# A change to a kernel

A Trainium2 kernel in raw Bass. Each change is traced through the code before it is run; then its result is given, and at the end why.

## The inputs

From the reference program:

~~~python
kernel_name = 'mk_macaron_d1_jaxref_r2_d80416'
_drawn_inputs = setup_inputs
def setup_inputs(seed: int=0):
    np.random.seed(seed)
    _w = jnp.asarray
    def _L0_attn_setup():
        import jax, jax.numpy as jnp
        import numpy as np
        BSZ, T, D, N, R = (2, 1024, 1024, 16, 128)
        key = jax.random.key(seed)
        ks = jax.random.split(key, 5)
        x = jax.random.normal(ks[0], (BSZ, T, D), dtype=jnp.float32)
        W_xproj = jax.random.normal(ks[1], (R + 2 * N, D), dtype=jnp.float32) * 0.02
        W_dt = jax.random.normal(ks[2], (D, R), dtype=jnp.float32) * 0.02
        b_dt = jnp.exp(jax.random.uniform(ks[3], (D,), minval=np.log(0.001), maxval=np.log(0.1)).astype(jnp.float32))
        A_log = jax.random.normal(ks[4], (D, N), dtype=jnp.float32) * 0.01
        D_param = jnp.ones((D,), dtype=jnp.float32)
        return {'x': x, 'W_xproj': W_xproj, 'W_dt': W_dt, 'b_dt': b_dt, 'A_log': A_log, 'D_param': D_param}
    _L0_attn_in = _L0_attn_setup()
    def _L0_ffn_setup():
        import jax, jax.numpy as jnp
        import numpy as np
        TOPK = 4
        key = jax.random.key(seed)
        k_x, k_a, k_b, k_w, k_bias = jax.random.split(key, 5)
        b, s, h, j, a, r = (4, 1024, 1024, 1024, 64, 16)
        x = jax.random.normal(k_x, (b, s, h), dtype=jnp.float32)
        A = jax.random.normal(k_a, (a, r, h), dtype=jnp.float32) * 0.02
        B = jax.random.normal(k_b, (a, j, r), dtype=jnp.float32) * 0.02
        W = jax.random.normal(k_w, (j, h), dtype=jnp.float32) * 0.02
        bias = jax.random.normal(k_bias, (j,), dtype=jnp.float32) * 0.02
        return {'x': x, 'A': A, 'B': B, 'W': W, 'bias': bias}
    _L0_ffn_in = _L0_ffn_setup()
    _d = {'L0_attn_x': _L0_attn_in['x'], 'L0_attn_W_xproj': _L0_attn_in['W_xproj'], 'L0_attn_W_dt': _L0_attn_in['W_dt'], 'L0_attn_b_dt': _L0_attn_in['b_dt'], 'L0_attn_A_log': _L0_attn_in['A_log'], 'L0_attn_D_param': _L0_attn_in['D_param'], 'L0_ffn_A': _L0_ffn_in['A'], 'L0_ffn_B': _L0_ffn_in['B'], 'L0_ffn_W': _L0_ffn_in['W'], 'L0_ffn_bias': _L0_ffn_in['bias']}
    _x0 = _d['L0_attn_x']
    _d['L0_attn_x'] = jax.random.normal(jax.random.fold_in(jax.random.key(seed), 1), (2, 2048, 1024), dtype=_x0.dtype)
    del _x0
    return _d
def setup_inputs(seed=0):
    import zlib
    import numpy as np
    out = dict(_drawn_inputs(seed))
    spreads = {'L0_attn_D_param': (1.0, 0.2)}
    factors = {'L0_attn_b_dt': 5.578, 'L0_attn_A_log': 8.0, 'L0_ffn_A': 3.11, 'L0_ffn_bias': 3.66}
    for name, (base, spread) in spreads.items():
        noise = np.random.default_rng([zlib.crc32(name.encode()), seed]).standard_normal(out[name].shape)
        drawn = base * np.exp(spread * noise) if base else spread * noise
        out[name] = jnp.asarray(drawn.astype(out[name].dtype))
    for name, factor in factors.items():
        out[name] = (out[name] * factor).astype(out[name].dtype)
    return out
~~~

## The kernel

This version passes the check below. Parts that the changes do not touch are left out, as marked.

~~~python
import concourse.bass as bass
from concourse import mybir
from contextlib import ExitStack
P = 128
NG = 32
TOPK = 4
EPS = 1e-5
X_SCALE = 1024.0
V_SCALE = 2.0 ** -21
NH = 4
NPR = 3
NXT = 3
# ... lines 13 to 18 left out
        self.u, self.kind, self.p, self.h = u, kind, u % 2, u // 2
# ... lines 20 to 23 left out
        self.after = None
        self.f1s, self.f2s, self.z_end = 0, 0, 0
def plan(NF, NCH, KD):
    NSL = NCH * NG + 3
    slot_unit, first = {}, 0
    for u in range(SCAN0, SCAN1):
        last = (u + 1 - SCAN0) * (NCH * NG) // (SCAN1 - SCAN0)
# ... lines 31 to 44 left out
    f1_at = [a.u for a in us if a.kind == 1]
    for n in range(NSL):
        us[slot_unit[n][0]].slots.append(n)
    NTL = NCH * KD
    prev = (0, 0)
    for t in range(NTL):
# ... lines 51 to 54 left out
        if t % KD == 0:
            f = f1_at[4 * (t // KD) + 3]
# ... lines 57 to 60 left out
    for a, b in zip(us, us[1:] + [None]):
        a.after = b
        f1s += a.kind == 1
        f2s += a.kind == 2
# ... lines 65 to 67 left out
def build(nc, x, AT, BT, WT, bias, WxT, WdtT, b_dt, A_log, D_par, out):
    f32, f16, bf16, i32 = mybir.dt.float32, mybir.dt.float16, mybir.dt.bfloat16, mybir.dt.int32
    ALU, ACT, AX = mybir.AluOpType, mybir.ActivationFunctionType, mybir.AxisListType
    RMAX = bass.bass_isa.ReduceOp.max
    BSZ, T, D = x.shape
    KD = D // P
    R16 = 16
    NE = AT.shape[1] // R16
    NS = 16
    NN = 4
    NJ = P // NN
# ... lines 79 to 81 left out
    NF = NTOK // P
    CT = 4 * P
    NCH = NTOK // CT
    CB = NCH // BSZ
    HF = D // 2
    KB = KD // 2
    NGRP = NCH * NG
    x_r = x.rearrange("b t d -> (b t) d")
    out_r = out.rearrange("b t d -> (b t) d")
    x2_d = nc.dram_tensor("x2_scratch", (NTOK, D), f32, kind="Internal").ap()
    xnT_d = nc.dram_tensor("xnT_scratch", (NTOK, D), f32, kind="Internal").ap()
# ... lines 93 to 98 stand in the diff
    dr_u = dr_d.rearrange("(u p) t -> p u t", p=P)
    US = plan(NF, NCH, KD)
    ctx = ExitStack()
    with ctx:
        def sb(name, shape, dt=f32):
            return ctx.enter_context(nc.sbuf_tensor(name, shape, dt))
        def sem(name):
            return ctx.enter_context(nc.semaphore(name))
        wA = sb("wA", [P, 2, KD, D], f16)
        wB = sb("wB", [P, 2, KD, D], f16)
        wW = sb("wW", [P, 2, KD, D], f16)
        wx = sb("wx", [P, KD, NX])
        wdt = sb("wdt", [RX, D])
        mreg = sb("mreg", [P, (4 * NH + 4 * NPR + 8 + NXT + 3) * CT])
        o = 0
        Hr = mreg[:, o:o + 4 * NH * CT].rearrange("p (g s t) -> p g s t", g=NH, s=4); o += 4 * NH * CT
        Dr = mreg[:, o:o + 2 * NPR * CT].rearrange("p (s t) -> p s t", s=2 * NPR); o += 2 * NPR * CT
        Ur = mreg[:, o:o + 2 * NPR * CT].rearrange("p (s t) -> p s t", s=2 * NPR); o += 2 * NPR * CT
        Br = mreg[:, o:o + 4 * CT].rearrange("p (s t) -> p s t", s=4); o += 4 * CT
        Cr = mreg[:, o:o + 4 * CT].rearrange("p (s t) -> p s t", s=4); o += 4 * CT
# ... lines 119 to 125 stand in the diff
        auxs3 = auxs[:, :].rearrange("p (k t) -> p k t", k=KD)
        xT = sb("xT", [P, 2, KD, P], f16)
        sel = sb("sel", [P, D])
        sel3 = sel[:, :].rearrange("p (a r) -> p a r", r=R16)
        un = sel[:, :].bitcast(f16).rearrange("p (c a r) -> p c a r", c=2, r=R16)
# ... lines 131 to 136 stand in the diff
        onesb = sb("onesb", [P, P], bf16)
        idf = sb("idf", [P, P])
        idh = sb("idh", [P, P], f16)
        Em = sb("Em", [P, NJ])
        nA = sb("nA", [P, P])
        hst = sb("hst", [P, P])
        bdt = sb("bdt", [P, KD])
        Dp = sb("Dp", [P, KD])
        n2 = sb("n2", [P, NE + 4])
        n2m = sb("n2m", [P, NE + 4])
# ... lines 147 to 153 stand in the diff
        lnb = {n: {k: sb(f"{n}_{k}", [P, w]) for k, w in
                   (("st", 12), ("mv", 2), ("ve", 1), ("r0", 1), ("t", 1), ("r", 1), ("nm", 1))} for n in ("ln1", "ln2")}
        def pb(name, shape, dt=f32):
            return ctx.enter_context(nc.psum_tensor(name, shape, dt))
        pv = pb("pv", [P, 2, HF])
        po = pb("po", [P, 2, HF])
        pt = pb("pt", [P, HF])
        pA = pb("pA", [P, 2, CT])
        py = pb("py", [P, CT])
        pth = (pt[:, :].bitcast(f16), pv[:, 0, :].bitcast(f16))
        ptn = (pv[:, 0, :], pt[:, :])
        pj = pv[:, 0, :]
# ... lines 166 to 174 stand in the diff
        s_stx = [sem(f"s_stx{n}") for n in range(2)]
        s_stn = sem("s_stn"); s_stp = sem("s_stp"); s_std = sem("s_std")
        s_mv = sem("s_mv"); s_xn = sem("s_xn")
        s_xT = sem("s_xT"); s_xhi = sem("s_xhi"); s_xlo = sem("s_xlo")
        s_vec = sem("s_vec"); s_sq = sem("s_sq"); s_n2 = sem("s_n2"); s_mk = sem("s_mk"); s_gm = sem("s_gm")
        s_u = sem("s_u"); s_uT = sem("s_uT"); s_uc = sem("s_uc")
        s_out = sem("s_out"); s_res = sem("s_res")
        s_mv2 = sem("s_mv2"); s_xn2 = sem("s_xn2")
        s_nT = sem("s_nT"); s_nc = sem("s_nc"); s_pj = sem("s_pj"); s_pc = sem("s_pc")
        s_yT = sem("s_yT"); s_ya = sem("s_ya")
        s_ldr = sem("s_ldr")
        s_ldb = [sem(f"s_ldb{n}") for n in range(4)]; s_ldc = [sem(f"s_ldc{n}") for n in range(4)]
        s_ldt = [sem(f"s_ldt{n}") for n in range(NXT)]; s_sty = [sem(f"s_sty{n}") for n in range(NXT)]
        s_ldd = [sem(f"s_ldd{n}") for n in range(NPR)]; s_ldu = [sem(f"s_ldu{n}") for n in range(NPR)]
        s_z = sem("s_z"); s_l = sem("s_l"); s_du = sem("s_du"); s_dc = sem("s_dc")
        s_dA = sem("s_dA"); s_sc = sem("s_sc"); s_sv = sem("s_sv"); s_bm = sem("s_bm"); s_cm = sem("s_cm")
        s_e = sem("s_e"); s_y = sem("s_y")
        block = ctx.enter_context(nc.Block())
        def column(i):
            return 16 * (i // 16 % KD) + i % 16
        def slot_of(a, n):
            return a.slots[n] if n < len(a.slots) else None
        def blocks_in(a):
            groups = [g for g in a.slots if g < NGRP]
# ... lines 199 to 219 stand in the diff
                if b.kind == 2:
                    row = b.v * P
                    sp.wait_ge(s_out, a.u * 2 + 2)
                    for n in range(NXT):
                        sp.wait_ge(s_sty[n], 16 * len(range(n, (b.v // 4 + 1) * KD, NXT)))
                    src = yT_d[row:row + P, :].rearrange("p (k t) -> p k t", t=P)
                    sp.dma_start(auxy, src).then_inc(s_ldy, 16)
            def load_x(b, a):
                sp.wait_ge(s_stx[b.p], b.h * 16)
                sp.wait_ge(s_xn2, a.f1s - (a.kind == 1))
                row = (b.w if b.kind == 1 else b.v) * P
                sp.dma_start(xin[:, b.p, :], (x_r if b.kind == 1 else x2_d)[row:row + P, :]).then_inc(s_ldx[b.p], 16)
            def pair_of(t, what, h):
                rows = dd_d[(2 * t + what) * P:(2 * t + what + 1) * P, :].rearrange("(j s) t -> j (s t)", s=4)
                return rows[:, 2 * h * CT:2 * (h + 1) * CT].unsqueeze(1).broadcast_to([NJ, NN, 2 * CT])
# ... lines 235 to 246 left out
            def spread_b(q, g):
                sp.wait_ge(s_stp, 32 * (4 * q + 4))
                sp.wait_ge(s_bm, 2 * max(NG * q - 4 + g + 1, 0) if q else 0)
                src = bc_d[NN * g:NN * (g + 1), q * CT:(q + 1) * CT].unsqueeze(0).broadcast_to([NJ, NN, CT])
                sp.dma_start(Br[:, g, :], src).then_inc(s_ldb[g], 16)
            def spread_c(q, g):
                sp.wait_ge(s_stp, 32 * (4 * q + 4))
                sp.wait_ge(s_cm, NG * q - 4 + g + 1 if q else 0)
                src = bc_d[NS + NN * g:NS + NN * (g + 1), q * CT:(q + 1) * CT].unsqueeze(0).broadcast_to([NJ, NN, CT])
                sp.dma_start(Cr[:, g, :], src).then_inc(s_ldc[g], 16)
            def load_ranks(q):
                sp.wait_ge(s_stp, 32 * (4 * q + 4))
                sp.wait_ge(s_z, KD * q)
                sp.dma_start(pieces(drT), dr_u[:, 4 * q:4 * q + 4, :]).then_inc(s_ldr, 16)
            def load_tile(t):
                q, k = t // KD, t % KD
# ... lines 263 to 267 left out
            def store_tile(t):
                q, k = t // KD, t % KD
                sp.wait_ge(s_y, t + 1)
                sp.dma_start(yT_u[:, 4 * q:4 * q + 4, k, :], pieces(xt[:, t % NXT, :])).then_inc(s_sty[t % NXT], 16)
            def slot(a, n):
                G = slot_of(a, n)
# ... lines 274 to 289 left out
            def unit(l, a, b):
                late = l if l and l.kind == 1 else None
# ... lines 292 to 296 left out
                if late:
                    sp.wait_ge(s_nc, late.w * 2 + 2)
                    sp.dma_start(xnT_d[late.w * P:(late.w + 1) * P, :], auxs[:, :]).then_inc(s_stn, 16)
# ... lines 300 to 317 left out
                dst = (x2_d if a.kind == 1 else out_r)[(a.w if a.kind == 1 else a.v) * P:, :][0:P, :]
                sp.dma_start(dst, xin[:, a.p, :]).then_inc(s_stx[a.p], 16)
# ... lines 320 to 323 left out
            for l, a in zip([None] + US, US):
# ... lines 325 to 328 left out
        def _(pool):
            pool.memset(idf[:, :], 0.0).then_inc(s_idz, 1)
            pool.memset(idh[:, :], 0.0).then_inc(s_idz, 1)
            pool.wait_ge(s_idz, 2)
            for m in (idf, idh):
# ... lines 334 to 342 stand in the diff
                pool.wait_ge(s_ldb[g], 16 * (G // NG + 1))
                b = Br[:, g, :].unsqueeze(1)
                pair = [(2 * t + h) % NPR for h in range(2)]
                if g in (1, 2) and pair[0] < pair[1]:
                    u = Ur[:, 2 * pair[0]:2 * pair[0] + 4, :]
                    pool.tensor_tensor(Hr[:, G % NH, :, :], u, b.broadcast_to([P, 4, CT]), ALU.mult).then_inc(s_bm, 2)
                    return
                for h in range(2):
                    pool.wait_ge(s_ldu[pair[h]], 16 * ((2 * t + h) // NPR + 1))
                    u = Ur[:, 2 * pair[h]:2 * pair[h] + 2, :]
                    pool.tensor_tensor(Hr[:, G % NH, 2 * h:2 * h + 2, :], u, b.broadcast_to([P, 2, CT]),
                                       ALU.mult).then_inc(s_bm, 1)
            def times_c(G):
                g = G % 4
                pool.wait_ge(s_sv, G + 1)
# ... lines 358 to 363 stand in the diff
                if G + 2 < NGRP:
                    times_b(G + 2)
                times_c(G)
        @block.tensor
        def _(pe):
            pe.wait_ge(s_id, 3)
            def blocks(dst, src, sem_done, idt):
                for k in range(KB):
                    last = nc.tensor.transpose(dst[:, k * P:(k + 1) * P], src(k), idt)
                last.then_inc(sem_done, 1)
            def product(dst, lhs, w, nb, third, first, stop):
                if third < 2:
                    for k in range(third * KB, (third + 1) * KB):
                        for wb in range(2):
                            last = nc.tensor.matmul(dst, lhs[:, 0, k, :], w[:, wb, k, nb * HF:(nb + 1) * HF],
                                                    start=(first and k == 0 and wb == 0), stop=False)
                else:
                    for k in range(KD):
                        last = nc.tensor.matmul(dst, lhs[:, 1, k, :], w[:, 0, k, nb * HF:(nb + 1) * HF],
                                                start=False, stop=(stop and k == KD - 1))
                return last
            def norm_blocks(b, half):
                if half == 0:
                    pe.wait_ge(s_xn, b.u + 1)
                pe.wait_ge(s_uc, max(b.u * 2 - half, 0))
                blocks(ptn[half], lambda k: xn[:, (half * KB + k) * P:(half * KB + k + 1) * P], s_xT, idf[:, :])
            def y_blocks(b, half):
                if half == 0:
                    pe.wait_ge(s_ldy, b.v * 16 + 16)
# ... lines 393 to 398 stand in the diff
                    pe.wait_ge(s_xlo, b.u * 2 + (1 if third == 0 else 2))
                last = product(pv[:, nb, :], xT, wA, nb, third, True, True)
# ... lines 401 to 406 stand in the diff
                product(po[:, nb, :], xT, wW, nb, third, False, False)
            def routed_blocks(a, part):
                pe.wait_ge(s_u, a.u * 2 + 1 + part)
                for k in range(KD):
# ... lines 411 to 416 stand in the diff
                if third == 2:
                    last.then_inc(s_out, 1)
            def scan_blocks(l, half):
                if half == 0:
                    pe.wait_ge(s_xn2, l.w + 1)
                else:
# ... lines 423 to 428 stand in the diff
                    for k in range(KD):
                        last = nc.tensor.matmul(pj[:, n * P:(n + 1) * P], wx[:, k, col:col + P], auxs3[:, k, :],
                                                start=(k == 0), stop=(k == KD - 1))
                last.then_inc(s_pj, 1)
            def z(a, pos):
# ... lines 434 to 436 left out
                q, k = t // KD, t % KD
# ... lines 438 to 442 left out
            def states(a, n):
                G = slot_of(a, n)
# ... lines 445 to 451 left out
                for s in range(4):
                    last = nc.tensor.matmul(py[32 * s:32 * s + 32, :], Em[:, :], Hr[:, G % NH, s, :],
                                            start=(g == 0), stop=(g == 3), tile_position=(0, 32 * s))
                last.then_inc(s_e, 1)
            def unit(l, a, b):
                late = l if l and l.kind == 1 else None
                y = b if b and b.kind == 2 else None
# ... lines 459 to 501 left out
                if b:
                    experts(b, 0, 0)
                if b:
                    experts(b, 0, 1)
                if b:
                    experts(b, 0, 2)
                if b:
                    pe.wait_ge(s_dc, a.z_end)
                    experts(b, 1, 0)
                if b:
                    experts(b, 1, 1)
# ... lines 513 to 540 stand in the diff
                nc.scalar.activation(t["ve"][:, :], t["mv"][:, 1:2], ACT.Identity, bias=cst[:, 0:1])
                nc.scalar.activation(t["nm"][:, :], t["mv"][:, 0:1], ACT.Identity, scale=-1.0)
                act.drain()
                nc.scalar.activation(t["r0"][:, :], t["r0"][:, :], ACT.Exp, scale=-0.5)
                act.drain()
                nc.scalar.activation(t["t"][:, :], t["ve"][:, :], ACT.Identity, scale=t["r0"][:, :])
                act.drain()
                nc.scalar.activation(t["t"][:, :], t["t"][:, :], ACT.Identity, scale=t["r0"][:, :])
                act.drain()
                scale = X_SCALE if scale_col == 1 else 1.0
                nc.scalar.activation(t["t"][:, :], t["t"][:, :], ACT.Identity, scale=-0.5 * scale,
                                     bias=cst[:, scale_col:scale_col + 1])
                act.drain()
                nc.scalar.activation(t["r"][:, :], t["t"][:, :], ACT.Identity, scale=t["r0"][:, :])
                act.drain()
                nc.scalar.activation(t["nm"][:, :], t["nm"][:, :], ACT.Identity, scale=t["r"][:, :])
                act.drain()
# ... lines 558 to 560 left out
            def normed(b, nT):
                act.wait_ge(s_nT, nT)
                nc.scalar.activation(xn[:, :], xin[:, b.p, :], ACT.Identity, scale=lnb["ln1"]["r"][:, :],
                                     bias=lnb["ln1"]["nm"][:, :]).then_inc(s_xn, 1)
            def high(b, half):
                act.wait_ge(s_xT, b.u * 2 + 1 + half)
                nc.scalar.activation(xT[:, 0, half * KB:(half + 1) * KB, :].rearrange("p k t -> p (k t)"), ptn[half],
                                     ACT.Copy).then_inc(s_xhi, 1)
            def squares(b, nb):
                act.wait_ge(s_vec, b.u * 2 + 1 + nb)
                if nb == 0:
                    act.wait_ge(s_uT, b.u * 2)
                nc.scalar.activation(sel[:, nb * HF:(nb + 1) * HF], pv[:, nb, :], ACT.Square).then_inc(s_sq, 1)
            def chosen(a):
                act.wait_ge(s_n2, a.u + 1)
                nc.scalar.activation(mask[:, :], n2m[:, 0:NE], ACT.Relu, scale=-1.0).then_inc(s_mk, 1)
            def routed_copy(a, part, y_done):
                act.wait_ge(s_uT, a.u * 2 + 1 + part)
                if part == 0:
                    act.wait_ge(s_yT, 2 * y_done)
                nc.scalar.activation(uT[:, part, :, :].rearrange("p k t -> p (k t)"), pth[part], ACT.Copy).then_inc(s_uc, 1)
            def normed2(a, xT_done):
# ... lines 583 to 585 left out
                nc.scalar.activation(xn[:, :], xin[:, a.p, :], ACT.Identity, scale=lnb["ln2"]["r"][:, :],
                                     bias=lnb["ln2"]["nm"][:, :]).then_inc(s_xn2, 1)
            def scan_input_copies(l, half):
# ... lines 589 to 591 left out
                nc.scalar.activation(auxs[:, half * HF:(half + 1) * HF], pt[:, :], ACT.Copy).then_inc(s_nc, 1)
            def projection_copies(l):
# ... lines 594 to 597 left out
                act.drain().then_inc(s_pc, 1)
            def magnitudes(a, pos):
# ... lines 600 to 602 left out
                k = t % KD
                act.wait_ge(s_z, t + 1)
                act.wait_ge(s_std, 32 * t)
                nc.scalar.activation(dd[:, 0, :], pz, ACT.Abs, bias=bdt[:, k:k + 1])
                nc.scalar.activation(dd[:, 1, :], pz, ACT.Relu, bias=bdt[:, k:k + 1])
            def softplus(a, pos):
# ... lines 609 to 611 left out
                act.drain()
                nc.scalar.activation(dd[:, 0, :], dd[:, 0, :], ACT.Exp, scale=-1.0)
                act.drain()
                nc.scalar.activation(pz, dd[:, 0, :], ACT.Ln, bias=1.0).then_inc(s_l, 1)
# ... lines 616 to 627 left out
            def decay(i):
# ... lines 629 to 634 left out
                nc.scalar.activation(pA[:, i % 2, :], Dr[:, 2 * (n % NPR) + i % 2, :], ACT.Exp, scale=nA[:, c:c + 1]).then_inc(s_dA, 1)
            def unit(l, a, b):
                late = l if l and l.kind == 1 else None
                first, count = blocks_in(a)
                def decays(lo, hi):
                    for i in range(lo, hi):
                        if count and i < count + 2:
                            decay(first + i)
                if a.u == SCAN0:
# ... lines 644 to 650 stand in the diff
                decays(2, 4)
                if late:
                    scan_input_copies(late, 1)
                decays(4, 5)
                magnitudes(a, 0)
# ... lines 656 to 662 left out
                routed_copy(a, 0, a.f2s + (b is not None and b.kind == 2))
# ... lines 664 to 669 left out
                if b:
                    normed(b, 2 * (a.f1s - (a.kind == 1)))
# ... lines 672 to 688 left out
                if a.kind == 1:
                    normed2(a, a.u * 2 + 4)
                decays(19, 20)
                if b:
                    squares(b, 0)
                decays(20, 22)
            act.wait_ge(s_eps, 1)
            prepare(US[0])
# ... lines 697 to 703 stand in the diff
        def _(dve):
            V = nc.vector
            V.memset(sc[:, :], 0.0)
            V.memset(brow[:, :], 0.0)
            V.memset(n2[:, NE:NE + 4], -1.0)
            V.memset(cst[:, 3:4], 0.0)
# ... lines 710 to 723 stand in the diff
                dve.drain()
                V.reciprocal(sc[:, 9:10], sc[:, 8:9])
# ... lines 726 to 779 stand in the diff
                    V.bn_stats(t["st"][:, 6 * n:6 * n + 6], src[:, n * HF:(n + 1) * HF])
                dve.drain()
                V.bn_aggr(t["mv"][:, :], t["st"][:, :]).then_inc(s_done, 1)
            def add_y(b, half):
                if half == 0:
                    dve.wait_ge(s_ldx[b.p], b.h * 16 + 16)
                dve.wait_ge(s_yT, b.v * 2 + 1 + half)
                dst = xin[:, b.p, half * HF:(half + 1) * HF]
                V.tensor_tensor(dst, pt[:, :], dst, ALU.add).then_inc(s_ya, 1)
            def unit_stats(b):
                if b.kind == 1:
                    dve.wait_ge(s_ldx[b.p], b.h * 16 + 16)
                else:
                    dve.drain()
                dve.wait_ge(s_xn, b.u)
                stats("ln1", xin[:, b.p, :], s_mv)
            def low_part(b, half):
                dve.wait_ge(s_xhi, b.u * 2 + 1 + half)
                hi = xT[:, 0, half * KB:(half + 1) * KB, :].rearrange("p k t -> p (k t)")
                lo = xT[:, 1, half * KB:(half + 1) * KB, :].rearrange("p k t -> p (k t)")
                V.tensor_tensor(lo, ptn[half], hi, ALU.subtract).then_inc(s_xlo, 1)
            def sums(a, nb):
                dve.wait_ge(s_sq, a.u * 2 + 1 + nb)
                V.tensor_reduce(n2[:, nb * NE // 2:(nb + 1) * NE // 2], sel3[:, nb * NE // 2:(nb + 1) * NE // 2, :],
                                AX.X, ALU.add)
            def choose(a):
                sums(a, 1)
                dve.drain()
                V.max(top[:, :], n2[:, 0:NE])
                dve.drain()
                V.memset(top[:, TOPK:8], -1.0)
                dve.drain()
                dve.wait_ge(s_mk, a.u)
                V.match_replace(out=n2m[:, :], in_to_replace=top[:, :], in_values=n2[:, :], imm_value=-1.0).then_inc(s_n2, 1)
            def gather(a):
                mask_b = mask[:, :].unsqueeze(2).broadcast_to([P, NE, R16])
                dve.wait_ge(s_mk, a.u + 1)
                V.tensor_tensor(sel3, pv[:, :, :].rearrange("p b (a r) -> p (b a) r", r=R16), mask_b,
                                ALU.mult).then_inc(s_gm, 1)
                dve.drain()
                V.tensor_reduce(pvs, sel[:, :].rearrange("p (a r) -> p r a", r=R16), AX.X, ALU.add)
                dve.drain()
                V.tensor_scalar(vh0[:, :], pvs, V_SCALE, None, ALU.mult)
                V.scalar_tensor_tensor(un[:, 0, :, :], mask_b, V_SCALE, pvs.unsqueeze(1).broadcast_to([P, NE, R16]),
                                       ALU.mult, ALU.mult).then_inc(s_u, 1)
                dve.drain()
                V.scalar_tensor_tensor(pvl, pvs, V_SCALE, vh0[:, :], ALU.mult, ALU.subtract)
                dve.drain()
                V.tensor_tensor(un[:, 1, :, :], mask_b, pvl.unsqueeze(1).broadcast_to([P, NE, R16]), ALU.mult).then_inc(s_u, 1)
            def result(a, nb):
                dve.wait_ge(s_out, a.u * 2 + 1 + nb)
                dst = xin[:, a.p, nb * HF:(nb + 1) * HF]
                V.scalar_tensor_tensor(dst, po[:, nb, :], sc[:, 3:4], dst, ALU.mult, ALU.add).then_inc(s_res, 1)
            def delta(a, pos):
# ... lines 834 to 837 left out
                V.tensor_tensor(pz, pz, dd[:, 1, :], ALU.add)
                dve.drain()
                dve.wait_ge(s_ldt[t % NXT], 16 * (t // NXT + 1))
                V.tensor_tensor(dd[:, 1, :], pz, xt[:, t % NXT, :], ALU.mult).then_inc(s_du, 1)
            def scan(i):
# ... lines 843 to 849 left out
                V.tensor_tensor_scan(h, pA[:, i % 2, :], h, before, ALU.mult, ALU.add).then_inc(s_sc, 1)
                if s == 3:
                    dve.drain()
                    V.tensor_reduce(hst[:, c - 3:c + 1], Hr[:, G % NH, :, CT - 1:CT], AX.X, ALU.add).then_inc(s_sv, 1)
            def sum_up(a, n):
# ... lines 855 to 859 left out
                V.scalar_tensor_tensor(xt[:, t % NXT, :], xt[:, t % NXT, :], Dp[:, t % KD:t % KD + 1], py[:, :],
                                       ALU.mult, ALU.add).then_inc(s_y, 1)
            def unit(l, a, b):
# ... lines 863 to 873 left out
                if b and b.kind == 2:
                    add_y(b, 0)
                scans(4, 6)
                if b and b.kind == 2:
# ... lines 878 to 893 left out
                delta(a, 2)
                if a.kind == 1:
                    dve.drain()
                    dve.wait_ge(s_xn2, a.w)
                    stats("ln2", xin[:, a.p, :], s_mv2)
# ... lines 899 to 908 stand in the diff
           L0_ffn_A, L0_ffn_B, L0_ffn_W, L0_ffn_bias):
    import numpy as np
    import concourse.bacc as bacc
    from concourse.bass_utils import run_bass_kernel_spmd
    c = np.ascontiguousarray
    x = np.asarray(L0_attn_x)
    D = x.shape[2]
    A, B, W = np.asarray(L0_ffn_A), np.asarray(L0_ffn_B), np.asarray(L0_ffn_W)
    blocks = D // P
    arrays = {
        "x": c(x),
# ... lines 920 to 926 stand in the diff
        "A_log": c(np.asarray(L0_attn_A_log).reshape(blocks, 4, 32, 4, 4).transpose(2, 4, 0, 3, 1).reshape(P, -1)),
        "D_par": c(np.asarray(L0_attn_D_param).reshape(blocks, P).T),
    }
    nc = bacc.Bacc("TRN2", target_bir_lowering=False, num_devices=1, dynamic_dma_scratch_size=1024)
    args = [nc.dram_tensor(n, a.shape, mybir.dt.from_np(a.dtype), kind="ExternalInput").ap() for n, a in arrays.items()]
    out = nc.dram_tensor("out", x.shape, mybir.dt.float32, kind="ExternalOutput").ap()
# ... lines 933 to 935 left out
~~~

## The check

Each version is built for the chip and then run in the instruction-level simulator with its race detector on. The run must end, and the outputs must be finite and agree with the reference within bounds. A version can fail by a data race, a semaphore race, a deadlock, NaN or inf, wrong values, a read of memory that it has not written, or a refusal by the build. The simulator fills memory that was never written with NaN and refuses most reads of bytes that still belong to an earlier tile.

## Change 1, to the kernel above

~~~diff
--- before.py
+++ after.py
@@ -93,6 +93,7 @@
     yT_d = nc.dram_tensor("yT_scratch", (NTOK, D), f32, kind="Internal").ap()
     dr_d = nc.dram_tensor("delta_rank_scratch", (NTOK, P), f32, kind="Internal").ap()
     bc_d = nc.dram_tensor("bc_scratch", (2 * NS, NTOK), f32, kind="Internal").ap()
+    bi_d = nc.dram_tensor("bias_scratch", (3, D), bf16, kind="Internal").ap()
     dd_d = nc.dram_tensor("delta_scratch", (NCH * D * 2, CT), f32, kind="Internal").ap()
     xnT_u = xnT_d.rearrange("(u p) (k t) -> p u k t", p=P, t=P)
     yT_u = yT_d.rearrange("(u p) (k t) -> p u k t", p=P, t=P)
@@ -119,7 +120,12 @@
         xt = mreg[:, o:o + NXT * CT].rearrange("p (s t) -> p s t", s=NXT); o += NXT * CT
         dd = mreg[:, o:o + 2 * CT].rearrange("p (s t) -> p s t", s=2); o += 2 * CT
         drT = mreg[:, o:o + CT]; o += CT
-        stage = [mreg[:, n * KD * D:(n + 1) * KD * D].rearrange("p (k n) -> p k n", k=KD) for n in range(2)]
+        NB5 = 5
+        pieces_of = mreg[:, 0:(2 * KD + NB5) * D].rearrange("p (c n) -> p c n", n=D)
+        stA = pieces_of[:, 0:KD, :]
+        stW = pieces_of[:, KD:2 * KD, :]
+        stB = pieces_of[:, 2 * KD:2 * KD + NB5, :]
+        stB2 = pieces_of[:, 0:KD - NB5, :]
         xin = sb("xin", [P, 2, D])
         xn = sb("xn", [P, D])
         auxs = sb("auxs", [P, D])
@@ -131,6 +137,9 @@
         un2 = sel[:, :].bitcast(f16).rearrange("p (c k q) -> p c k q", c=2, k=KD)
         uT = sb("uT", [P, 2, KD, P], f16)
         auxy = uT[:, :, :, :].rearrange("p c k t -> p (c k t)").bitcast(f32).rearrange("p (k t) -> p k t", k=KD)
+        bia = auxs[:, 0:KD]
+        bir = auxs[:, KD:2 * KD]
+        bi3 = auxs[:, 2 * KD:4 * KD].bitcast(bf16)[:, 0:3 * KD].rearrange("p (r k) -> p r k", r=3)
         drs = auxs[:, 0:P]
         bcs = auxs[:, P:2 * P]
         brow = sb("brow", [P, D], bf16)
@@ -147,7 +156,8 @@
         top = sb("top", [P, 8])
         mask = sb("mask", [P, NE])
         vh0 = sb("vh0", [P, R16], f16)
-        amx = sb("amx", [P, 4])
+        amx = sb("amx", [P, 12])
+        amm = sb("amm", [P, 4])
         amr = sb("amr", [P, 4])
         sc = sb("sc", [P, 16])
         cst = sb("cst", [P, 4])
@@ -166,9 +176,14 @@
         pvs = pv[:, 0, 0:R16]
         pvl = pv[:, 0, R16:2 * R16]
         pz = pv[:, 1, :]
-        s_wld = [sem(f"s_wld{n}") for n in range(3)]
+        s_ldA = [sem(f"s_ldA{n}") for n in range(KD // 2)]
+        s_ldW = [sem(f"s_ldW{n}") for n in range(KD // 2)]
+        s_ldB = [sem(f"s_ldB{n}") for n in range(4)]
+        s_hiA = sem("s_hiA"); s_hiB = sem("s_hiB"); s_hiW = sem("s_hiW"); s_scA = sem("s_scA"); s_scB = sem("s_scB")
+        s_loA = sem("s_loA"); s_loAp = sem("s_loAp"); s_loW = sem("s_loW"); s_loB = sem("s_loB"); s_loBp = sem("s_loBp")
+        s_bld = sem("s_bld"); s_bst = sem("s_bst"); s_bsc = sem("s_bsc")
         s_cst = sem("s_cst"); s_idz = sem("s_idz"); s_id = sem("s_id"); s_amx = sem("s_amx"); s_amr = sem("s_amr")
-        s_scl = sem("s_scl"); s_whi = sem("s_whi"); s_wlo = sem("s_wlo"); s_bp = sem("s_bp"); s_bmv = sem("s_bmv")
+        s_scl = sem("s_scl"); s_bp = sem("s_bp"); s_bmv = sem("s_bmv")
         s_nA = sem("s_nA"); s_set = sem("s_set"); s_eps = sem("s_eps")
         s_ldx = [sem(f"s_ldx{n}") for n in range(2)]
         s_ldy = sem("s_ldy")
@@ -199,21 +214,28 @@
             return (4 * groups[0], 4 * len(groups)) if groups else (0, 0)
         @block.sync
         def _(sp):
-            sp.dma_start(stage[0], AT.rearrange("(k p) n -> p k n", p=P)).then_inc(s_wld[0], 16)
-            sp.dma_start(stage[1], WT.rearrange("(k p) n -> p k n", p=P)).then_inc(s_wld[2], 16)
+            sp.dma_start(xin[:, 0, :], x_r[0:P, :]).then_inc(s_ldx[0], 16)
+            A_r, W_r, B_r = (w.rearrange("(k p) n -> p k n", p=P) for w in (AT, WT, BT))
+            for n in range(KD // 2):
+                sp.dma_start(stA[:, 2 * n:2 * n + 2, :], A_r[:, 2 * n:2 * n + 2, :]).then_inc(s_ldA[n], 16)
+            sp.dma_start(bia, bias).then_inc(s_bld, 16)
+            for n in range(KD // 2):
+                sp.dma_start(stW[:, 2 * n:2 * n + 2, :], W_r[:, 2 * n:2 * n + 2, :]).then_inc(s_ldW[n], 16)
+            for n in range(2):
+                sp.dma_start(stB[:, 2 * n:2 * n + 2, :], B_r[:, 2 * n:2 * n + 2, :]).then_inc(s_ldB[n], 16)
+            sp.dma_start(stB[:, 4:NB5, :], B_r[:, 4:NB5, :]).then_inc(s_ldB[2], 16)
+            sp.wait_ge(s_bp, 1)
+            sp.dma_start(bi_d.rearrange("r (p k) -> p r k", k=KD), bi3).then_inc(s_bst, 16)
+            sp.wait_ge(s_hiA, KD - NB5)
+            sp.wait_ge(s_loA, KD - NB5)
+            sp.dma_start(stB2, B_r[:, NB5:KD, :]).then_inc(s_ldB[3], 16)
             sp.dma_start(bdt[:, :], b_dt).then_inc(s_cst, 16)
             sp.dma_start(Dp[:, :], D_par).then_inc(s_cst, 16)
             sp.dma_start(nA[:, :], A_log).then_inc(s_cst, 16)
             sp.dma_start(wx[:, :, :], WxT.rearrange("(k p) n -> p k n", p=P)).then_inc(s_cst, 16)
             sp.dma_start(wdt[:, :], WdtT).then_inc(s_cst, 16)
-            sp.dma_start(uT[0:1, :, :, :].rearrange("p c k t -> p (c k t)").bitcast(f32), bias).then_inc(s_cst, 16)
-            sp.dma_start(xin[:, 0, :], x_r[0:P, :]).then_inc(s_ldx[0], 16)
-            sp.wait_ge(s_whi, 1)
-            sp.wait_ge(s_wlo, 1)
-            sp.dma_start(stage[0], BT.rearrange("(k p) n -> p k n", p=P)).then_inc(s_wld[1], 16)
-            sp.wait_ge(s_bp, 1)
-            for n in range(2):
-                sp.dma_start(brow[n + 1:n + 2, :], auxs[0:1, n * HF:(n + 1) * HF].bitcast(bf16)).then_inc(s_bmv, 16)
+            sp.wait_ge(s_bst, 16)
+            sp.dma_start(brow[0:3, :], bi_d).then_inc(s_bmv, 16)
             def pieces(a):
                 return a.rearrange("p (u t) -> p u t", t=P)
             def load_y(b, a):
@@ -334,9 +356,11 @@
                 pool.affine_select(out=m[:, :], in_=m[:, :], compare_op=ALU.not_equal, fill=1.0, base=0,
                                    pattern=[[-1, P]], channel_multiplier=1).then_inc(s_id, 1)
             pool.memset(onesb[:, :], 1.0).then_inc(s_id, 1)
-            for n in range(3):
-                pool.wait_ge(s_amx, n + 1)
-                pool.partition_all_reduce(amr[:, n:n + 1], amx[:, n:n + 1], P, RMAX).then_inc(s_amr, 1)
+            def largest(n):
+                pool.wait_ge(s_amx, (1, 3, 2)[n])
+                pool.partition_all_reduce(amr[:, n:n + 1], amm[:, n:n + 1], P, RMAX).then_inc(s_amr, 1)
+            def low(w, k, src):
+                return pool.tensor_tensor(w[:, 1, k, :], src, w[:, 0, k, :], ALU.subtract)
             def times_b(G):
                 t, g = G // 4, G % 4
                 pool.wait_ge(s_e, max(G - NH + 1, 0))
@@ -358,6 +382,15 @@
                 pool.wait_ge(s_ldc[g], 16 * (G // NG + 1))
                 h = Hr[:, G % NH, :, :]
                 pool.tensor_tensor(h, h, Cr[:, g, :].unsqueeze(1).broadcast_to([P, 4, CT]), ALU.mult).then_inc(s_cm, 1)
+            largest(0)
+            for k in range(KD - NB5, KD):
+                pool.wait_ge(s_scA, k + 1 - (KD - NB5))
+                low(wA, k, stA[:, k, :]).then_inc(s_loAp, 1)
+            largest(2)
+            largest(1)
+            for k in range(KB, KD):
+                pool.wait_ge(s_scB, k + 1 - KB)
+                low(wB, k, stB[:, k, :] if k < NB5 else stB2[:, k - NB5, :]).then_inc(s_loBp, 1)
             times_b(0)
             times_b(1)
             for G in range(NGRP):
@@ -393,6 +426,42 @@
                 else:
                     pe.wait_ge(s_ya, b.v * 2 + 1)
                 blocks(pt, lambda k: auxy[:, half * KB + k, :], s_yT, idf[:, :])
+            def first_experts(b):
+                for k in range(KD):
+                    pe.wait_ge(s_hiA, k + 1)
+                    if k == 0:
+                        pe.wait_ge(s_xhi, 2)
+                    for nb in range(2):
+                        nc.tensor.matmul(pv[:, nb, :], xT[:, 0, k, :], wA[:, 0, k, nb * HF:(nb + 1) * HF],
+                                         start=(k == 0), stop=False)
+                pe.wait_ge(s_xlo, 2)
+                for k in range(KD):
+                    for nb in range(2):
+                        nc.tensor.matmul(pv[:, nb, :], xT[:, 1, k, :], wA[:, 0, k, nb * HF:(nb + 1) * HF],
+                                         start=False, stop=False)
+                pe.wait_ge(s_loA, KD - NB5)
+                for nb in range(2):
+                    for k in range(KD):
+                        if k >= KD - NB5:
+                            pe.wait_ge(s_loAp, k + 1 - (KD - NB5))
+                        last = nc.tensor.matmul(pv[:, nb, :], xT[:, 0, k, :], wA[:, 1, k, nb * HF:(nb + 1) * HF],
+                                                start=False, stop=(k == KD - 1))
+                    last.then_inc(s_vec, 1)
+            def first_base(a):
+                pe.wait_ge(s_bsc, 1)
+                for nb in range(2):
+                    nc.tensor.matmul(po[:, nb, :], onesb[:, :], brow[:, nb * HF:(nb + 1) * HF], start=True, stop=False)
+                for k in range(KD):
+                    pe.wait_ge(s_hiW, k + 1)
+                    for part in range(2):
+                        for nb in range(2):
+                            nc.tensor.matmul(po[:, nb, :], xT[:, part, k, :], wW[:, 0, k, nb * HF:(nb + 1) * HF],
+                                             start=False, stop=False)
+                for k in range(KD):
+                    pe.wait_ge(s_loW, k + 1)
+                    for nb in range(2):
+                        nc.tensor.matmul(po[:, nb, :], xT[:, 0, k, :], wW[:, 1, k, nb * HF:(nb + 1) * HF],
+                                         start=False, stop=False)
             def experts(b, nb, third):
                 if nb == 0 and third != 1:
                     pe.wait_ge(s_xhi, b.u * 2 + 2)
@@ -401,6 +470,10 @@
                 if third == 2:
                     last.then_inc(s_vec, 1)
             def base(a, nb, third):
+                if a.u == 0:
+                    if nb == 0 and third == 0:
+                        first_base(a)
+                    return
                 if third == 0:
                     pe.wait_ge(s_res, max(a.u * 2 - 1 + nb, 0))
                     nc.tensor.matmul(po[:, nb, :], onesb[:, :], brow[:, nb * HF:(nb + 1) * HF], start=True, stop=False)
@@ -411,6 +484,12 @@
                     last = nc.tensor.transpose(pth[part][:, k * P:(k + 1) * P], un2[:, part, k, :], idh[:, :])
                 last.then_inc(s_uT, 1)
             def routed(a, nb, third):
+                if a.u == 0 and nb == 0 and third == 0:
+                    pe.wait_ge(s_hiB, KB)
+                    pe.wait_ge(s_loB, KB)
+                elif a.u == 0 and nb == 0 and third == 1:
+                    pe.wait_ge(s_hiB, KD)
+                    pe.wait_ge(s_loBp, KD - KB)
                 if nb == 0 and third != 1:
                     pe.wait_ge(s_uc, a.u * 2 + (1 if third == 0 else 2))
                 last = product(po[:, nb, :], uT, wB, nb, third, False, True)
@@ -423,6 +502,9 @@
                     pe.wait_ge(s_nc, l.w * 2 + 1)
                 blocks(pt, lambda k: xn[:, (half * KB + k) * P:(half * KB + k + 1) * P], s_nT, idf[:, :])
             def scan_products(a, l):
+                if l.w == 0:
+                    pe.wait_ge(s_cst, 16 * 5)
+                    pe.wait_ge(s_set, 1)
                 pe.wait_ge(s_nc, l.w * 2 + 2)
                 pe.wait_ge(s_u, a.u * 2 + 2)
                 for n, col in enumerate((0, NX - P)):
@@ -513,28 +595,18 @@
                 if b:
                     experts(b, 1, 2)
                 states(a, 4)
-            pe.wait_ge(s_cst, 16 * 6)
-            pe.wait_ge(s_wlo, 3)
-            pe.wait_ge(s_whi, 3)
-            pe.wait_ge(s_bmv, 32)
-            pe.wait_ge(s_set, 1)
             norm_blocks(US[0], 0)
             norm_blocks(US[0], 1)
-            for nb in range(2):
-                for third in range(3):
-                    experts(US[0], nb, third)
+            first_experts(US[0])
             for l, a in zip([None] + US, US):
                 unit(l, a, a.after)
         @block.scalar
         def _(act):
             act.preload_act_table_set("natural_log_exp_and_others")
-            for n, (w, st, col) in enumerate(((wA, 0, 0), (wB, 0, 1), (wW, 1, 2))):
-                act.wait_ge(s_scl, 1 if n == 0 else 2)
-                for k in range(KD):
-                    last = nc.scalar.activation(w[:, 0, k, :], stage[st][:, k, :], ACT.Identity, scale=sc[:, col:col + 1])
-                last.then_inc(s_whi, 1)
-            act.wait_ge(s_cst, 16 * 6)
-            nc.scalar.activation(nA[:, :], nA[:, :], ACT.Exp).then_inc(s_nA, 1)
+            def weight(w, k, src, col, s_hi, s_scaled=None):
+                nc.scalar.activation(w[:, 0, k, :], src, ACT.Identity, scale=sc[:, col:col + 1]).then_inc(s_hi, 1)
+                if s_scaled:
+                    nc.scalar.activation(src, src, ACT.Identity, scale=sc[:, col:col + 1]).then_inc(s_scaled, 1)
             def refine(ln, scale_col):
                 t = lnb[ln]
                 nc.scalar.activation(t["r0"][:, :], t["mv"][:, 1:2], ACT.Ln, bias=cst[:, 0:1])
@@ -644,7 +716,8 @@
                     act.wait_ge(s_set, 1)
                     decay(0)
                     decay(1)
-                squares(a, 1)
+                if a.u:
+                    squares(a, 1)
                 chosen(a)
                 if late:
                     scan_input_copies(late, 0)
@@ -697,7 +770,18 @@
             normed(US[0], 0)
             high(US[0], 0)
             high(US[0], 1)
+            act.wait_ge(s_scl, 1)
+            for k in range(KD):
+                weight(wA, k, stA[:, k, :], 0, s_hiA, s_scA if k >= KD - NB5 else None)
+            act.wait_ge(s_scl, 2)
+            for k in range(KD):
+                weight(wW, k, stW[:, k, :], 2, s_hiW)
             squares(US[0], 0)
+            squares(US[0], 1)
+            for k in range(KD):
+                weight(wB, k, stB[:, k, :] if k < NB5 else stB2[:, k - NB5, :], 1, s_hiB, s_scB if k >= KB else None)
+            act.wait_ge(s_cst, 16 * 5)
+            nc.scalar.activation(nA[:, :], nA[:, :], ACT.Exp).then_inc(s_nA, 1)
             for l, a in zip([None] + US, US):
                 unit(l, a, a.after)
         @block.vector
@@ -710,14 +794,16 @@
             V.memset(cst[:, 0:1], EPS)
             V.memset(cst[:, 1:2], 1.5 * X_SCALE)
             V.memset(cst[:, 2:3], 1.5).then_inc(s_eps, 1)
-            order = ((0, 0, 0), (1, 0, 1), (2, 1, 2))
             dve.drain()
-            def largest(n, st, ld):
-                dve.wait_ge(s_wld[ld], 16)
-                V.tensor_reduce(amx[:, n:n + 1], stage[st].rearrange("p k n -> p (k n)"), AX.X, ALU.max,
-                                apply_absolute_value=True).then_inc(s_amx, 1)
+            def largest(n, piece, src, ld):
+                dve.wait_ge(ld, 16)
+                V.tensor_reduce(amx[:, 4 * n + piece:4 * n + piece + 1], src.rearrange("p k n -> p (k n)"), AX.X, ALU.max,
+                                apply_absolute_value=True)
+            def largest_of(n):
+                dve.drain()
+                V.tensor_reduce(amm[:, n:n + 1], amx[:, 4 * n:4 * n + 4], AX.X, ALU.max).then_inc(s_amx, 1)
             def power(n):
-                dve.wait_ge(s_amr, n + 1)
+                dve.wait_ge(s_amr, (1, 3, 2)[n])
                 V.tensor_scalar(sc[:, 8:9].bitcast(i32), amr[:, n:n + 1].bitcast(i32), 0x7F800000, None, ALU.bitwise_and)
                 dve.drain()
                 V.tensor_scalar(sc[:, 8:9], sc[:, 8:9], 2.0 ** -40, 2.0 ** 40, ALU.max, ALU.min)
@@ -726,54 +812,9 @@
                 dve.drain()
                 V.tensor_scalar(sc[:, 4 + n:5 + n], sc[:, 9:10], 2.0 ** 13, None, ALU.mult)
                 dve.drain()
-            def low(w, st, col, n):
-                dve.wait_ge(s_whi, n + 1)
-                for k in range(KD):
-                    last = V.scalar_tensor_tensor(w[:, 1, k, :], stage[st][:, k, :], sc[:, col:col + 1], w[:, 0, k, :],
-                                                  ALU.mult, ALU.subtract)
-                last.then_inc(s_wlo, 1)
-            largest(*order[0])
-            power(0)
-            V.tensor_copy(sc[:, 0:1], sc[:, 4:5]).then_inc(s_scl, 1)
-            low(wA, 0, 0, 0)
-            largest(*order[1])
-            largest(*order[2])
-            power(1)
-            power(2)
-            V.tensor_tensor(sc[:, 10:11], sc[:, 4:5], sc[:, 5:6], ALU.mult)
-            dve.drain()
-            V.tensor_scalar(sc[:, 10:11], sc[:, 10:11], 2.0 ** -7, None, ALU.mult)
-            V.tensor_scalar(sc[:, 11:12], sc[:, 6:7], X_SCALE, None, ALU.mult)
-            dve.drain()
-            V.tensor_tensor(sc[:, 12:13], sc[:, 10:11], sc[:, 11:12], ALU.min)
-            V.reciprocal(sc[:, 13:14], sc[:, 4:5])
-            dve.drain()
-            V.tensor_scalar(sc[:, 1:2], sc[:, 12:13], sc[:, 13:14], 2.0 ** 7, ALU.mult, ALU.mult)
-            V.reciprocal(sc[:, 14:15], sc[:, 12:13])
-            V.tensor_scalar(sc[:, 2:3], sc[:, 12:13], 1.0 / X_SCALE, None, ALU.mult).then_inc(s_scl, 1)
-            dve.drain()
-            V.tensor_scalar(sc[:, 3:4], sc[:, 14:15], 0.5, None, ALU.mult)
-            dve.wait_ge(s_cst, 16 * 6)
-            brw = uT[0:1, :, :, :].rearrange("p c k t -> p (c k t)").bitcast(f32)
-            b2, b3 = (auxs[0:1, n * HF:(n + 1) * HF].bitcast(bf16) for n in range(2))
-            V.tensor_scalar(xn[0:1, :], brw, sc[0:1, 12:13], None, ALU.mult)
-            dve.drain()
-            V.tensor_copy(brow[0:1, :], xn[0:1, :])
-            dve.drain()
-            V.tensor_tensor(xn[0:1, :], xn[0:1, :], brow[0:1, :], ALU.subtract)
-            dve.drain()
-            V.tensor_copy(b2, xn[0:1, :])
-            dve.drain()
-            V.tensor_tensor(xn[0:1, :], xn[0:1, :], b2, ALU.subtract)
-            dve.drain()
-            V.tensor_copy(b3, xn[0:1, :]).then_inc(s_bp, 1)
-            low(wB, 0, 1, 1)
-            low(wW, 1, 2, 2)
-            dve.wait_ge(s_id, 2)
-            V.tensor_reduce(Em[:, :], idf[:, :].rearrange("p (j n) -> p j n", n=NN), AX.X, ALU.add)
-            dve.wait_ge(s_nA, 1)
-            V.tensor_scalar(nA[:, :], nA[:, :], -1.0, None, ALU.mult)
-            dve.drain().then_inc(s_set, 1)
+            def low(w, k, src, col, s_hi):
+                dve.wait_ge(s_hi, k + 1)
+                return V.scalar_tensor_tensor(w[:, 1, k, :], src, sc[:, col:col + 1], w[:, 0, k, :], ALU.mult, ALU.subtract)
             def stats(ln, src, s_done):
                 t = lnb[ln]
                 for n in range(2):
@@ -899,10 +940,65 @@
                 scans(17, 20)
                 if b:
                     sums(b, 0)
+            def combine():
+                V.tensor_tensor(sc[:, 10:11], sc[:, 4:5], sc[:, 5:6], ALU.mult)
+                dve.drain()
+                V.tensor_scalar(sc[:, 10:11], sc[:, 10:11], 2.0 ** -7, None, ALU.mult)
+                V.tensor_scalar(sc[:, 11:12], sc[:, 6:7], X_SCALE, None, ALU.mult)
+                dve.drain()
+                V.tensor_tensor(sc[:, 12:13], sc[:, 10:11], sc[:, 11:12], ALU.min)
+                V.reciprocal(sc[:, 13:14], sc[:, 4:5])
+                dve.drain()
+                V.tensor_scalar(sc[:, 1:2], sc[:, 12:13], sc[:, 13:14], 2.0 ** 7, ALU.mult, ALU.mult)
+                V.reciprocal(sc[:, 14:15], sc[:, 12:13])
+                V.tensor_scalar(sc[:, 2:3], sc[:, 12:13], 1.0 / X_SCALE, None, ALU.mult).then_inc(s_scl, 1)
+                dve.drain()
+                V.tensor_scalar(sc[:, 3:4], sc[:, 14:15], 0.5, None, ALU.mult)
+            def split_bias():
+                dve.wait_ge(s_bld, 16)
+                V.tensor_copy(bi3[:, 0, :], bia)
+                dve.drain()
+                V.tensor_tensor(bir, bia, bi3[:, 0, :], ALU.subtract)
+                dve.drain()
+                V.tensor_copy(bi3[:, 1, :], bir)
+                dve.drain()
+                V.tensor_tensor(bir, bir, bi3[:, 1, :], ALU.subtract)
+                dve.drain()
+                V.tensor_copy(bi3[:, 2, :], bir).then_inc(s_bp, 1)
             unit_stats(US[0])
+            for n in range(KD // 2):
+                largest(0, n, stA[:, 2 * n:2 * n + 2, :], s_ldA[n])
+            largest_of(0)
+            split_bias()
+            power(0)
+            V.tensor_copy(sc[:, 0:1], sc[:, 4:5]).then_inc(s_scl, 1)
             low_part(US[0], 0)
             low_part(US[0], 1)
+            for k in range(KD - NB5):
+                low(wA, k, stA[:, k, :], 0, s_hiA).then_inc(s_loA, 1)
+            for n in range(KD // 2):
+                largest(2, n, stW[:, 2 * n:2 * n + 2, :], s_ldW[n])
+            largest_of(2)
+            for n in range(2):
+                largest(1, n, stB[:, 2 * n:2 * n + 2, :], s_ldB[n])
+            largest(1, 2, stB[:, 4:NB5, :], s_ldB[2])
+            largest(1, 3, stB2, s_ldB[3])
+            largest_of(1)
+            power(2)
+            power(1)
+            combine()
+            dve.wait_ge(s_bmv, 16)
+            V.tensor_scalar(brow[0:3, :], brow[0:3, :], sc[0:3, 12:13], None, ALU.mult).then_inc(s_bsc, 1)
+            for k in range(KD):
+                low(wW, k, stW[:, k, :], 2, s_hiW).then_inc(s_loW, 1)
             sums(US[0], 0)
+            for k in range(KB):
+                low(wB, k, stB[:, k, :], 1, s_hiB).then_inc(s_loB, 1)
+            dve.wait_ge(s_id, 2)
+            V.tensor_reduce(Em[:, :], idf[:, :].rearrange("p (j n) -> p j n", n=NN), AX.X, ALU.add)
+            dve.wait_ge(s_nA, 1)
+            V.tensor_scalar(nA[:, :], nA[:, :], -1.0, None, ALU.mult)
+            dve.drain().then_inc(s_set, 1)
             for l, a in zip([None] + US, US):
                 unit(l, a, a.after)
 def kernel(L0_attn_x, L0_attn_W_xproj, L0_attn_W_dt, L0_attn_b_dt, L0_attn_A_log, L0_attn_D_param,
@@ -920,7 +1016,7 @@
         "AT": c(A.reshape(-1, D).T),
         "BT": c(B.transpose(0, 2, 1).reshape(-1, B.shape[1])),
         "WT": c(W.T),
-        "bias": c(np.asarray(L0_ffn_bias).reshape(1, -1)),
+        "bias": c(np.asarray(L0_ffn_bias).reshape(P, -1)),
         "WxT": c(np.asarray(L0_attn_W_xproj).T),
         "WdtT": c(np.asarray(L0_attn_W_dt).T),
         "b_dt": c(np.asarray(L0_attn_b_dt).reshape(blocks, P).T),
~~~

### Trace

1. The diff in order.
 - `bi_d`: new DRAM scratch (3, D) in bf16.
 - `mreg`: `stage` is replaced by `stA`, `stW`, `stB`, `stB2`.
 - `bia`, `bir`, `bi3` are views in `auxs`. `amx` grows to 12 columns, and `amm` is new.
 - Semaphores: `s_wld`, `s_whi`, `s_wlo` go. `s_ldA/W/B`, `s_hi*`, `s_lo*`, `s_sc*`, `s_bld`, `s_bst`, `s_bsc` come.
 - SP: loads come in pieces, and the bias goes through DRAM into `brow[0:3]`.
 - Pool: `largest` in the order 0, 2, 1, with `low` on the last pieces of A and B.
 - PE: `first_experts`, `first_base`, extra waits in `routed` and `scan_products`; the prologue waits go.
 - ACT: `weight`, a new prologue, and `squares(a, 1)` only when `a.u`.
 - DVE: setup work is interleaved with unit 0. The host reshapes bias to (P, 8).

2. Space in `mreg`. D is 1024, KD 8, CT 512, NB5 5. The pieces need (16 + 5) * 1024 = 21504 columns. `mreg` holds (16 + 12 + 8 + 3 + 3) * 512 = 21504. The views end exactly at the edge. `stA` is 0..8191, `stW` 8192..16383, `stB` 16384..21503, and `stB2` is 0..3071, over `stA` pieces 0 to 2.

3. Does the `stB2` load overwrite A too early? SP waits `s_hiA >= 3` and `s_loA >= 3`. ACT increments `s_hiA` for k = 0, 1, 2 after reading those pieces. DVE does `for k in range(KD - NB5)`, three increments. Pool touches only pieces 3 to 7 of A. The maximum reads precede these on DVE. The overlay is guarded.

4. The maxima. DVE writes `amx` columns 0..3 for A, 8..11 for W and 4..7 for B, four pieces each, so every column is written before its reduction. `largest_of` drains first. `s_amx` goes 1 for A, 2 for W, 3 for B. Pool waits `(1, 3, 2)[n]` in the order 0, 2, 1, thus 1, 2, 3, and `power` uses the same tuple on `s_amr`. The values match.

5. Could the start deadlock? SP waits `s_bp`, which DVE raises in `split_bias` after the A maxima and the bias load, all issued earlier by SP. For `stB2`, DVE must run `low(wA, k, ...)` for k = 0..2, needing ACT's `s_hiA`, needing `s_scl >= 1`, raised before it. Pool reaches `largest(2)` after five `s_scA` increments from ACT, which depend on `s_scl >= 1`. ACT starts W at `s_scl >= 2`; DVE reaches `combine` with no wait on W's high part. No cycle appears in the printed lines.

6. In-place scaling. ACT writes `w[:, 0, k, :]` and then `src` for k = 3..7 of A and k = 4..7 of B. Pool subtracts after `s_scA` 1..5 and `s_scB` 1..4. DVE's `low` covers A's 0..2 and B's 0..3, which are disjoint pieces. The DVE maximum reads come before `s_scl`. The operands are all in SBUF, legal for Pool.

7. Bias. `bi3` has shape [P, 3, 8] in bf16, 24 elements in `auxs` columns 16..27. The DRAM row takes element p * 8 + k, which agrees with `reshape(P, -1)`. SP waits `s_bst` before reading `bi_d` back into rows 0..2, and DVE waits `s_bmv` before scaling. `brow` was zeroed on DVE early; the chain through `s_bp` orders the load after it. PE waits `s_bsc`. Scaling by a power of two keeps the split.

8. PE on unit 0 before experts. `norm_blocks(US[0], 0)` transposes into `ptn[0]` and `norm_blocks(US[0], 1)` into `ptn[1]`, where `ptn = (pv[:, 0, :], pt[:, :])`. So the first half of the transposed input lives in `pv[:, 0, :]`, the same bank the experts accumulate into. Two engines must read it before it is overwritten: ACT in `high(US[0], 0)`, and DVE in `low_part(US[0], 0)`, which does `V.tensor_tensor(lo, ptn[half], hi, ALU.subtract).then_inc(s_xlo, 1)`.

9. What does PE wait for before overwriting that bank? In `first_experts` with k = 0: `pe.wait_ge(s_hiA, k + 1)`, so 1, then `pe.wait_ge(s_xhi, 2)`. Then nb = 0 runs `nc.tensor.matmul(pv[:, nb, :], xT[:, 0, k, :], ..., start=(k == 0), stop=False)`, a write to `pv[:, 0, :]`. `pe.wait_ge(s_xlo, 2)` comes only after all 16 high matmuls. The kept `experts` waits `s_xlo` at 1 for third 0, covering precisely that half.

10. Does another edge cover the DVE read? `s_xhi >= 2` proves ACT's two copies, not the DVE read. `s_hiA >= 1` comes from ACT's first weight piece, behind `act.wait_ge(s_scl, 1)`. DVE raises it with `V.tensor_copy(sc[:, 0:1], sc[:, 4:5]).then_inc(s_scl, 1)`, and only then issues `low_part(US[0], 0)`. The increment precedes the read in DVE's queue, so it says nothing about it. Later `s_hiA` values depend on ACT alone. Nothing returns from `low_part` to PE before the first matmul.

11. Concretely: after `s_scl` = 1, DVE starts `low_part(US[0], 0)` on `pv` bank 0 while ACT converts A piece 0 and raises `s_hiA` to 1, whereupon PE writes the same bank, all partitions. DVE has a short copy ahead and ACT a 1024-element one, so DVE may win in time, but that is timing and not order. The Trainium skill, in "PSUM — Partial Sum Buffer", says TensorE writes and VectorE reads of one bank and quadrant must be guarded by semaphores and are not arbitrated. If PE won, `lo` would also be computed from partial sums. The pair is unordered on every schedule.

12. Remaining places. `pt`, the second half, is next written after later waits, and `first_experts` does not touch it. `xT[:, 1]` is read after `s_xlo >= 2`. `first_base` waits `s_hiW` and `s_loW` per k. `routed` on unit 0 waits `s_hiB` 4 then 8, with `s_loB` 4 and `s_loBp` 4. `squares(US[0], 1)` moves into the prologue, and the guard keeps the `s_sq` count. Pool's `times_b(0)` writes columns 0..2047 after its own reads of `stB2` and after `s_scB` 4.

13. Weighing: counts, space and progress all hold. The one fault is the write of `pv[:, 0, :]` by PE's first expert matmul, unordered with the DVE read in `low_part(US[0], 0)`. It lies in the prologue, before any output. The forecast is that the race detector reports this pair, even if the simulated values happen to come out right.

Verdict before the run: it fails with a data race (chance of passing: 5 in 100).

### Result

The version failed with a data race.

~~~text
PsumBankConflict: PSUM bank conflict (core 0): PE WRITE(pv) and the earlier DVE READ(pv) both use PSUM bank 0, partitions 0-31, and nothing orders them: the earlier instruction is DVE instruction #26 and engine PE is only synchronized with DVE instructions through #25.
Prior Instruction I-25939 : DVE TensorTensor wait:S[s_xhi]>=1 out=[dt.float16@xT_set+1024:[[2048, 128], [1, 512]]] in=[dt.float32@pv_set:[[1024, 128], [1, 512]], dt.float16@xT_set:[[2048, 128], [1, 512]]] op=AluOpType.subtract  update:S[s_xlo]++1
Current Instruction I-4118 :  PE Matmult wait:S[s_xhi]>=2 out=[dt.float32@pv_set:[[1024, 128], [1, 512]]] in=[dt.float16@wA_set:[[16384, 128], [1, 512]], dt.float16@xT_set:[[2048, 128], [1, 128]]] start_tensor_calc=True stop_tensor_calc=False tile_size=(128, 128) tile_position=(0, 0) 
~~~

## Trying a fix

Steps 8 to 11 found this fault: DVE #26 is `low_part(US[0], 0)` reading `pv` bank 0, and PE, synchronized only through #25, overwrites it after `s_xhi>=2`. PE needs the first `s_xlo` increment before its first matmul; waiting there leaves both queues' order intact.

~~~diff
--- before.py
+++ after.py
@@ -432,4 +432,5 @@
                     if k == 0:
                         pe.wait_ge(s_xhi, 2)
+                        pe.wait_ge(s_xlo, 1)
                     for nb in range(2):
                         nc.tensor.matmul(pv[:, nb, :], xT[:, 0, k, :], wA[:, 0, k, nb * HF:(nb + 1) * HF],
~~~

The first `s_xlo` increment belongs to the DVE read of bank 0, so the wait orders that read before either high matmul. DVE reaches it without needing PE's experts, and its second increment follows the first in queue order, so neither a deadlock nor a semaphore race follows. The remaining risk is a second fault in the reworked prologue or in left-out lines, hidden so far because the run stopped early; the printed guards appear complete. Chance of passing: 86 in 100.

The patched version passed the check.

The patched version passed the simulator's check; it was not run on a chip. That confirms the cause and bears out the forecast on progress and semaphore counts. The added wait cures the fault: it counts just the increment of the read of bank 0. It gives up the overlap of the first high-part matmuls, bank 1 included, with that read.

## Why change 1 failed

The Trainium skill's PSUM page requires a semaphore between accesses by two engines to one bank and quadrant. Before the change `experts(US[0], nb, third)` protected this one: its first third waits `s_xlo` at `b.u * 2 + 1` = 1, and `first_experts` bypasses it.

The chip does not arbitrate, so an overlap there raises `PSUM_COLLISION` and can corrupt data. Whether the timing on a chip meets it is not run.

The trace in hindsight. The forecast was right. Steps 9 and 10 decided it, and both hold: the first took the missing `s_xlo` wait before the matmul, the second showed that the `s_scl` increment precedes the read in DVE's queue and orders nothing after it. The recounts agree: 21504 columns in `mreg`, 16 high-part matmuls, `s_xlo` 1 for the first half. Step 12's remark that `pt` is written "after later waits" was not traced and rests partly on left-out lines. The patched version settles the doubts on deadlock, the `stB2` overlay and the bias path for the simulator only. No second fault showed.

To carry over. When a specialised copy of a matmul routine replaces the general one, check that its first write to each PSUM bank is ordered, directly or through a chain of waits, after every earlier access by another engine to the same bank and quadrant. An increment gives that order only if it belongs to that access or to a later instruction that completes after it.
